# A change to a kernel

A Trainium2 kernel in raw Bass. Each change is traced through the code before it is run; then its result is given, and at the end why.

## The inputs

From the reference program:

~~~python
kernel_name = 'mk_conv_preact_d2_conv_nhwc768_r4_8ce5f4'
~~~

The reference program's inputs, by name, type and shape:

~~~text
x: float32 [1, 16, 16, 192]
L0_conv_w_qkv: float32 [576, 192]
L0_conv_b_qkv: float32 [576]
L0_conv_w_pool_q: float32 [3, 3, 1, 16]
L0_conv_w_pool_k: float32 [3, 3, 1, 16]
L0_conv_w_pool_v: float32 [3, 3, 1, 16]
L0_conv_g_q: float32 [16]
L0_conv_b_q: float32 [16]
L0_conv_g_k: float32 [16]
L0_conv_b_k: float32 [16]
L0_conv_g_v: float32 [16]
L0_conv_b_v: float32 [16]
L0_conv_rel_pos_h: float32 [127, 16]
L0_conv_rel_pos_w: float32 [127, 16]
L0_conv_w_proj: float32 [192, 192]
L0_conv_b_proj: float32 [192]
L1_conv_qkv_w: float32 [192, 576]
L1_conv_qkv_b: float32 [576]
L1_conv_FacTu_w: float32 [192, 16]
L1_conv_q_facts_w: float32 [16, 16]
L1_conv_v_facts_w: float32 [16, 16]
L1_conv_FacTv_w: float32 [16, 192]
L1_conv_rel_pos_h: float32 [95, 16]
L1_conv_rel_pos_w: float32 [95, 16]
L1_conv_proj_w: float32 [192, 192]
L1_conv_proj_b: float32 [192]
~~~

## The kernel

This version passes the check below. Parts that the changes do not touch are left out, as marked.

~~~python
from contextlib import ExitStack
import concourse.bass as bass
from concourse import mybir
F32 = mybir.dt.float32
F32R = mybir.dt.float32r
ALU = mybir.AluOpType
ACT = mybir.ActivationFunctionType
AXX = mybir.AxisListType.X
SIDE = 16
TOK = SIDE * SIDE
DIM = 192
HEADS = 12
HD = DIM // HEADS
HALF = DIM // 2
GROUP = 6
QT = TOK // 128
HG = HEADS // 4
PAIRS = HEADS // 2
PARITY = (slice(0, 64), slice(64, 128))
REL = 2 * SIDE - 1
PADDED = SIDE + 2
TAPS = 9
EPS = 1e-5
D_SPLIT = 5
A, B, D, C, E = range(5)
PARTS = {
# ... lines 27 to 32 left out
ROWS = {A: 128, B: 128, D: 128, C: 128, E: 64}
ID0, CEN0, AVG0, SUM0 = 0, 128, 256, 384
STACK0, STACKC0 = SUM0 + 128, SUM0 + 192
NCST = STACKC0 + 64
ROUNDS = (TAPS + 1) // 2
# ... lines 38 to 40 left out
MASK = 63
GRP0 = 65
YB0 = GRP0 + HALF
NVEC = YB0 + 2
def q_place(h):
    return (A, h) if h < 8 else (D, h - 8)
def k_place(h):
    return (B, h) if h < 8 else (D, h - 4)
def attention_blocks(nc, x_t, w_qkv0, w_qkv1, consts, hots, vectors, neg_hot, rel, lora, biases, v_bias1, w_proj, out_t):
    with ExitStack() as ctx:
        def sb(name, shape, dt=F32):
            return ctx.enter_context(nc.sbuf_tensor(name, shape, dt))
        def sem(name):
            return ctx.enter_context(nc.semaphore(name))
        def sems(name):
            return [sem(f"{name}_{b}") for b in range(2)]
        xs = [sb(f"x_{i}", [HALF + 1, 2, TOK]) for i in range(2)]
# ... lines 58 to 67 left out
        w1 = sb("w1", [HALF, 2, 3 * DIM])
# ... lines 69 to 77 left out
        lo_w = sb("lo_w", [64, 2 * DIM + 64])
        add_w = sb("add_w", [HALF + 1, 2, HALF])
        lo_t = sb("lo_t", [64, DIM])
# ... lines 81 to 84 left out
        warm = sb("warm", [128, 128], mybir.dt.bfloat16)
# ... lines 86 to 111 left out
        bank = [ctx.enter_context(nc.psum_tensor(f"bank{i}", [128, 512], F32)) for i in range(8)]
        ring = [bank[1], bank[4], bank[6], bank[0]]
        key_banks = [bank[2], bank[3], bank[2], bank[3]] * 2 + [bank[2], bank[3], bank[4], bank[0]]
        pick_banks = {(0, 0): (bank[6], bank[0]), (0, 1): (bank[2],), (0, 2): (bank[5], bank[5]),
                      (1, 0): (bank[6], bank[0]), (1, 1): (bank[5], bank[3]), (1, 2): (bank[5], bank[5])}
        mt_ps = bank[2][0:66, 0:TOK]
        y_ps = [bank[7][0:HALF, 0:TOK], bank[6][0:HALF, 0:TOK]]
        rows_ps = [bank[7][:, 0:DIM], bank[6][:, 0:DIM]]
        o_ps = [bank[i][:, 0:TOK] for i in (5, 1, 5)]
        sum_ps = [bank[i][:, 0:TOK] for i in (5, 1, 3)]
        qkv_ps = [bank[i][:, 0:TOK] for i in range(5)]
        qkv1_ps = [bank[i][:, 0:TOK] for i in (0, 3, 2)]
        cen_ps = {t: bank[i][:, 0:TOK] for t, i in ((A, 0), (B, 2), (D, 5), (C, 7), (E, 7))}
        acc_ps = {A: (bank[6], bank[7]), C: (bank[7], bank[3])}
        var_ps = {t: bank[i][:, c:c + TOK] for t, i, c in ((A, 1, 0), (B, 1, 0), (D, 5, TOK), (C, 7, TOK), (E, 7, TOK))}
        turn_ps, group_ps, v_ps = {C: bank[7], E: bank[7]}, bank[4][0:HALF], bank[7]
        ident = cst[:, ID0:ID0 + 128]
        centre = cst[:, CEN0:CEN0 + 128]
        average = cst[:, AVG0:AVG0 + 128]
        group_avg = vec[0:HALF, GRP0:GRP0 + HALF]
        sum_sel = cst[:, SUM0:SUM0 + 128]
        ident_stack = cst[:, STACK0:STACK0 + 64]
        centre_stack = cst[:, STACKC0:STACKC0 + 64]
        d_x = sems("d_x")
        d_w0, d_wv, d_cst, d_vec, d_w1 = map(sem, ("d_w0", "d_wv", "d_cst", "d_vec", "d_w1"))
        d_nhot, d_rel, d_lora, d_vb, d_wp = map(sem, ("d_nhot", "d_rel", "d_lora", "d_vb", "d_wp"))
        d_hot = sem("d_hot")
        d_bias = sem("d_bias")
        add_set = sem("add_set")
        x_ones = sem("x_ones")
        d_out = sem("d_out")
        warm_set = sem("warm_set")
        zeroed = sem("zeroed")
        mx_zeroed = sem("mx_zeroed")
# ... lines 146 to 154 left out
        lora_t = sem("lora_t")
        lora_c = sem("lora_c")
        lora_w = sem("lora_w")
        w1_set = sem("w1_set")
# ... lines 159 to 167 left out
        logged = sem("logged")
        rstd_set = sem("rstd_set")
        scaled = sem("scaled")
        full_set = sem("full_set")
        v_turned = sem("v_turned")
        gn_stat, gn_mom, gn_in = map(sems, ("gn_stat", "gn_mom", "gn_in"))
# ... lines 174 to 178 left out
        hi_set, lo_set = sems("hi_set"), sems("lo_set")
        picked = sems("picked")
        moved_q, moved_k = sems("moved_q"), sems("moved_k")
# ... lines 182 to 191 left out
        keyed = sems("keyed")
        exped = sems("exped")
        weighed = sems("weighed")
        o_copied = sems("o_copied")
        summed = sems("summed")
        s_logged, s_rec = sems("s_logged"), sems("s_rec")
        normed = sems("normed")
        y_done = sems("y_done")
        x_set = sem("x_set")
        out_ready = sems("out_ready")
        order0 = [A, B, D, C, E]
        order1 = [A, B, D]
        cen_order = [A, B, D, C, E]
        n_cen = {t: i + 1 for i, t in enumerate(cen_order)}
        place3 = {A: 0, B: 1, D: 2}
        n_padded = {t: i + 1 for i, t in enumerate(order0)}
        def unit_rel_dst(g, r, low):
            return r2[64 * r + 32 * low:64 * r + 32 * low + 32, 2 * g:2 * g + 2, :]
        pick_order = [[(0, 0), (0, 1), (1, 0), (2, 0), (2, 1)],
                      [(0, 0), (0, 1), (1, 0), (1, 1), (2, 0), (2, 1)]]
        def n_picked(b, g, n):
            return pick_order[b].index((g, n)) + 1
        def n_moved_k(b, g):
            return sum((k, 1) in pick_order[b] for k in range(g + 1))
        def ring_bank(g, n):
            return ring[(6 * g + n) % 4]
        def unit_rel_src(g, r):
            return ring_bank(g, r)[0:32, :].rearrange("p (n j) -> p j n", j=2)
        lora_ps = [bank[i][0:HALF, 0:2 * DIM].rearrange("p (t n) -> p t n", t=2) for i in (5, 5)]
        block = ctx.enter_context(nc.Block())
        @block.sync
        def _(sp):
            sp.dma_start(xs[0][0:HALF, 0, :], x_t[0:HALF, :]).then_inc(d_x[0], 16)
            sp.dma_start(w0[:, :, 0:2 * DIM], w_qkv0.rearrange("(t p) n -> p t n", p=HALF)[:, :, 0:2 * DIM]).then_inc(d_w0, 16)
            sp.dma_start(w0[:, :, 2 * DIM:], w_qkv0.rearrange("(t p) n -> p t n", p=HALF)[:, :, 2 * DIM:]).then_inc(d_wv, 16)
            sp.dma_start(relt[:], rel).then_inc(d_rel, 16)
            sp.dma_start(w1[:], w_qkv1.rearrange("(t p) n -> p t n", p=HALF)).then_inc(d_w1, 16)
            sp.dma_start(vb1[:], v_bias1).then_inc(d_vb, 16)
            sp.dma_start(add_w[HALF:HALF + 1].rearrange("p t n -> p (t n)"), biases).then_inc(d_bias, 16)
            sp.wait_ge(lo_set[0], 2)
            for j in range(2):
                t, i = k_place(4 + 2 * j)
                for k, part in enumerate((hi, lo, hi, lo)):
                    sp.dma_start(k2[k:128:4, 2 + j, :].bitcast(F32),
                                 part[16 * i:16 * i + 32, place3[t], :].bitcast(F32)).then_inc(k_rows, 16)
            sp.wait_ge(full_set, n_cen[A])
            sp.wait_ge(mx_zeroed, 3)
            for h in range(8):
                sp.dma_start(q_res[32 * (h % 4):32 * (h % 4) + HD, h // 4, :], full[HD * h:HD * h + HD, A, :]).then_inc(q_own, 16)
            sp.wait_ge(full_set, n_cen[D])
            for n in range(8):
                first = 32 * (n % 4) + HD + 1
                sp.dma_start(q_res[first:first + 8, n // 4, :], full[8 * n:8 * n + 8, D, :]).then_inc(q_own, 16)
            for q in range(QT):
                sp.wait_ge(out_ready[q], 1)
                sp.dma_start(out_t[q * 128:(q + 1) * 128, :], rows_out[:, q, :]).then_inc(d_out, 16)
            sp.wait_ge(d_out, 32)
        @block.gpsimd
        def _(pool):
            pool.memset(warm[:], 0.0).then_inc(warm_set, 1)
            pool.memset(pad[:], 0.0).then_inc(zeroed, 1)
            pool.memset(rel_w[:, 0::2, :, 16:32].bitcast(F32), 0.0)
            pool.memset(rel_w[:, 1::2, :, 0:16].bitcast(F32), 0.0).then_inc(rel_zeroed, 1)
            pool.memset(pick[:].bitcast(F32), 0.0).then_inc(zeroed, 1)
            pool.memset(ones[:], 1.0)
            pool.memset(va[:], 0.0).then_inc(zeroed, 1)
            pool.wait_ge(zeroed, 3)
            pool.memset(va[:, :, :, HD:HD + 1], 1.0).then_inc(ones_set, 1)
            pool.wait_ge(id_set, 2)
            pool.dma_start(hot2[:], hots).then_inc(d_hot, 16)
            pool.memset(mx[:].bitcast(F32), 0.0).then_inc(mx_zeroed, 1)
            pool.memset(mt[:].bitcast(F32), 0.0).then_inc(mx_zeroed, 1)
            pool.memset(q_res[:], 0.0).then_inc(mx_zeroed, 1)
            pool.wait_ge(d_cst, 16)
            ident_two = bass.AP(ident.tensor, ident.offset, [[ident.ap[0][0], HALF], [0, 2], [1, HALF]])
            pool.tensor_copy(add_w[0:HALF], ident_two).then_inc(add_set, 1)
            pool.wait_ge(add_set, 1)
            pool.wait_ge(rel_split, 1)
            pool.wait_ge(mx_zeroed, 2)
            def windows(b):
                for k in (2 * b, 2 * b + 1):
                    row = relt_s[:, k, 0:1]
                    src = bass.AP(row.tensor, row.offset, [list(row.ap[0]), [1, SIDE], [1, SIDE]])
                    first = 16 * (k % 2)
                    pool.tensor_scalar(rel_w[:, k, :, first:first + 16], src, HD ** 0.5, None, ALU.mult).then_inc(rel_set, 1)
            windows(0)
            def convolve_pool(t, s, first, taps_before, sums_before):
                r = ROWS[t]
                acc = conv_p[0:r, s, :]
                for i, k in enumerate(range(first, TAPS)):
                    src = pad[0:r, t, k // 3:k // 3 + SIDE, k % 3:k % 3 + SIDE]
                    w = vec[0:r, TAP0 + 9 * t + k:TAP0 + 9 * t + k + 1]
                    if i == 0:
                        pool.tensor_scalar(acc.rearrange("p (a c) -> p a c", a=SIDE), src, w, None, ALU.mult).then_inc(p_sum, 1)
                    else:
                        if i >= 3:
                            pool.wait_ge(p_sum, sums_before + i - 1)
                        tap = tap_p[0:r, i % 2, :]
                        pool.tensor_scalar(tap.rearrange("p (a c) -> p a c", a=SIDE), src, w, None, ALU.mult).then_inc(p_tap, 1)
                        pool.wait_ge(p_tap, taps_before + i)
                        pool.wait_ge(p_sum, sums_before + i)
                        pool.tensor_tensor(acc, acc, tap, ALU.add).then_inc(p_sum, 1)
            pool.wait_ge(rel_set, 2)
            pool.wait_ge(padded, n_padded[D])
            convolve_pool(D, 0, D_SPLIT, 0, 0)
            pool.wait_ge(padded, n_padded[E])
            pool.wait_ge(p_sum, TAPS - D_SPLIT)
            convolve_pool(E, 1, 0, TAPS - D_SPLIT - 1, TAPS - D_SPLIT)
            pool.wait_ge(p_sum, 2 * TAPS - D_SPLIT)
            windows(1)
        @block.scalar
        def _(act):
            act.preload_act_table_set("natural_log_exp_and_others")
            act.dma_start(xs[0][0:HALF, 1, :], x_t[HALF:DIM, :]).then_inc(d_x[1], 16)
            act.dma_start(vec[:], vectors).then_inc(d_vec, 16)
            act.dma_start(cst[:], consts).then_inc(d_cst, 16)
            act.dma_start(lo_w[:], lora).then_inc(d_lora, 16)
            act.dma_start(nhot[:], neg_hot).then_inc(d_nhot, 16)
            act.dma_start(wp[:], w_proj).then_inc(d_wp, 16)
            def group_rstd(b):
                act.wait_ge(gn_var[b], 1)
                act.activation(glog[:], gvar[:], ACT.Ln).then_inc(gn_log[b], 1)
                act.wait_ge(gn_log[b], 1)
                act.activation(grstd[:], glog[:], ACT.Exp, scale=-0.5).then_inc(gn_rstd[b], 1)
            def tile_stats(t):
                r, n = ROWS[t], n_cen[t]
                act.wait_ge(centred, n)
                act.activation(sq[0:r, t, :], cen_ps[t][0:r], ACT.Square).then_inc(squared, 1)
            def tile_rstd(t):
                r, n = ROWS[t], n_cen[t]
                act.wait_ge(varied, n)
                act.activation(lnl[0:r, t, :], var_ps[t][0:r], ACT.Ln, bias=vec[0:r, MASK + 1:MASK + 2]).then_inc(logged, 1)
                act.wait_ge(logged, n)
                act.activation(rstd[0:r, t, :], lnl[0:r, t, :], ACT.Exp, scale=-0.5).then_inc(rstd_set, 1)
            def move_q(b, g):
                act.wait_ge(picked[b], n_picked(b, g, 0))
                act.activation(q2[:, 2 * g:2 * g + 2, :], pick_banks[b, g][0][:, :].rearrange("p (j n) -> p j n", j=2),
                               ACT.Copy).then_inc(moved_q[b], 1)
            def move_k(b, g):
                act.wait_ge(picked[b], n_picked(b, g, 1))
                act.activation(k2[:, 2 * g:2 * g + 2, :], pick_banks[b, g][1][:, :].rearrange("p (j n) -> p j n", j=2),
                               ACT.Copy).then_inc(moved_k[b], 1)
            def rel_high(b, g, r):
                act.wait_ge(rel_done[b], 2 * g + r + 1)
                act.activation(unit_rel_dst(g, r, 0), unit_rel_src(g, r), ACT.Copy).then_inc(rel_h[b], 1)
            def copy_maxima(b, g):
                act.wait_ge(max_t[b], g + 1)
                if b == 0 and g == 0:
                    act.wait_ge(mx_zeroed, 2)
                act.activation(mt[0:66, g, :], mt_ps, ACT.Copy).then_inc(max_c[b], 1)
            def exponentials(b, h):
                act.wait_ge(keyed[b], h + 1)
                act.activation(pt[:, h, :, :], key_banks[h][:, :].rearrange("p (k n) -> p k n", k=QT),
                               ACT.Exp, scale=HD ** -0.5).then_inc(exped[b], 1)
            def o_copy(b, g):
                act.wait_ge(weighed[b], g + 1)
                act.activation(os_[:, g, :], o_ps[g], ACT.Copy).then_inc(o_copied[b], 1)
            def group_tail(b, g):
                act.wait_ge(summed[b], g + 1)
                act.activation(slog[:, g, :], sum_ps[g], ACT.Ln).then_inc(s_logged[b], 1)
                act.wait_ge(s_logged[b], g + 1)
                act.activation(srec[:, g, :], slog[:, g, :], ACT.Exp, scale=-1.0).then_inc(s_rec[b], 1)
            def first_stage(b, between={}):
                move_q(b, 0)
                if 0 in between:
                    between[0]()
                rel_high(b, 0, 0)
                rel_high(b, 0, 1)
                move_k(b, 0)
            def stage(b, s, between={}):
                g = s - 1
                rel_high(b, s, 0)
                copy_maxima(b, g)
                rel_high(b, s, 1)
                if 0 in between:
                    between[0]()
                exponentials(b, 4 * g)
                exponentials(b, 4 * g + 1)
                if g >= 1:
                    o_copy(b, g - 1)
                if 1 in between:
                    between[1]()
                exponentials(b, 4 * g + 2)
                if 2 in between:
                    between[2]()
                exponentials(b, 4 * g + 3)
                if 3 in between:
                    between[3]()
            def last_stage(b):
                group_tail(b, HG - 3)
                copy_maxima(b, HG - 1)
                o_copy(b, HG - 2)
                if b == 0:
                    tile_rstd(E)
                exponentials(b, 4 * (HG - 1))
                exponentials(b, 4 * (HG - 1) + 1)
                exponentials(b, 4 * (HG - 1) + 2)
                exponentials(b, 4 * (HG - 1) + 3)
                if b == 0:
                    v_to_tokens_e()
                group_tail(b, HG - 2)
                group_tail(b, HG - 1)
            def copy_lora():
                act.wait_ge(lora_t, 1)
                act.activation(lo_t[:], bank[5][0:64, 0:DIM], ACT.Copy).then_inc(lora_c, 1)
            def set_picks(*versions):
                act.wait_ge(zeroed, 2)
                idv = ident.rearrange("p (i c) -> p i c", i=8)
                for v, copies in versions:
                    for k in copies:
                        act.activation(pick[:, v, :, k:64:4], idv, ACT.Copy).then_inc(picks_set, 1)
            def pad_tile(i):
                t = order0[i]
                r = ROWS[t]
                act.wait_ge(projected[0], i + 1)
                act.wait_ge(d_vec, 16)
                act.activation(pad[0:r, t, 1:1 + SIDE, 1:1 + SIDE],
                               qkv_ps[i][0:r].rearrange("p (a c) -> p a c", a=SIDE), ACT.Identity,
                               bias=vec[0:r, BQKV0 + t:BQKV0 + t + 1]).then_inc(padded, 1)
            def q_tap_matrices():
                act.wait_ge(d_cst, 16)
                for k in range(TAPS):
                    act.activation(taps_m[:, 0, k, :], ident_stack, ACT.Copy,
                                   scale=vec[:, TAP0 + 9 * A + k:TAP0 + 9 * A + k + 1]).then_inc(qtaps_set, 1)
            def halves(t):
                for r in range(2):
                    act.wait_ge(convolved, 2 * (A, C).index(t) + r + 1)
                    act.activation(conv_q[:, r, :], acc_ps[t][r][:, 0:TOK], ACT.Copy).then_inc(halves_out, 1)
            def high(t):
                act.wait_ge(full_set, n_cen[t])
                act.activation(hi[:, place3[t], :], full[:, t, :], ACT.Copy).then_inc(hi_set[0], 1)
            def v_to_tokens_e():
                act.wait_ge(v_turned, 2)
                act.wait_ge(ones_set, 1)
                act.activation(va[:, :, 8:12, 0:HD],
                               turn_ps[E][:, 0:QT * HD * 4].rearrange("p (q h c) -> p q h c", q=QT, c=HD), ACT.Copy).then_inc(v_set[0], 1)
            group_rstd(0)
            act.wait_ge(d_vec, 16)
            q_tap_matrices()
            act.wait_ge(zeroed, 1)
            pad_tile(0)
            pad_tile(1)
            set_picks((0, (0, 1)), (1, (2, 3)), (2, (0, 2)), (3, (1, 3)))
            halves(A)
            pad_tile(2)
            tile_stats(A)
            pad_tile(3)
            tile_rstd(A)
            tile_stats(B)
            copy_lora()
            high(A)
            tile_rstd(B)
            pad_tile(4)
            def b_and_c():
                high(B)
                halves(C)
            first_stage(0, {0: b_and_c})
            move_q(0, 1)
            tile_stats(D)
            tile_stats(C)
            tile_rstd(D)
            def q_and_c():
                move_q(0, 2)
                tile_rstd(C)
            stage(0, 1, {0: lambda: high(D), 1: q_and_c})
            stage(0, 2, {3: lambda: tile_stats(E)})
            last_stage(0)
            group_rstd(1)
            def high1(t):
                i = order1.index(t)
                act.wait_ge(projected[1], i + 1)
                act.activation(hi[:, place3[t], :], qkv1_ps[i], ACT.Identity,
                               bias=vec[:, BQKV1 + place3[t]:BQKV1 + place3[t] + 1]).then_inc(hi_set[1], 1)
            high1(A)
            high1(B)
            first_stage(1)
            move_q(1, 1)
            move_k(1, 1)
            high1(D)
            stage(1, 1, {0: lambda: move_q(1, 2)})
            stage(1, 2)
            last_stage(1)
            act.wait_ge(y_done[1], 2)
            act.activation(rows_out[:, 1, :], rows_ps[1], ACT.Copy).then_inc(out_ready[1], 1)
        @block.vector
        def _(dve):
            def stream(b, t):
                return xs[b][0:HALF, t, :]
            def group_norm_in(b):
                for t in range(2):
                    if b == 0:
                        dve.wait_ge(d_x[t], 16)
                    if b == 1:
                        dve.wait_ge(y_done[0], t + 1)
                        dve.scalar_tensor_tensor(out=stream(1, t), in0=y_ps[t], scalar=vec[0:HALF, YB0 + t:YB0 + t + 1],
                                                 in1=stream(0, t), op0=ALU.add, op1=ALU.add).then_inc(x_set, 1)
                        dve.wait_ge(x_set, t + 1)
                    dve.bn_stats(stats[:, t, :], stream(b, t)).then_inc(gn_stat[b], 1)
                    if b == 1:
                        dve.wait_ge(gn_stat[b], t + 1)
                        dve.bn_aggr(mom[:, t, :], stats[:, t, :]).then_inc(gn_mom[b], 1)
                for t in range(2):
                    if b == 0:
                        dve.wait_ge(gn_stat[b], t + 1)
                        dve.bn_aggr(mom[:, t, :], stats[:, t, :]).then_inc(gn_mom[b], 1)
                dve.wait_ge(gn_mom[b], 2)
                dve.tensor_tensor(sums[:], mom[:, :, 0], mom[:, :, 0], ALU.mult).then_inc(gn_in[b], 1)
                if b == 1:
                    add_lora(0)
# ... lines 501 to 512 left out
            def normalise(t):
                r, n = ROWS[t], n_cen[t]
                dve.wait_ge(rstd_set, n)
                dve.tensor_tensor(nrm[0:r, t, :], cen_ps[t][0:r], rstd[0:r, t, :], ALU.mult).then_inc(scaled, 1)
                dve.wait_ge(scaled, n)
                dve.tensor_scalar(full[0:r, t, :], nrm[0:r, t, :], vec[0:r, LNG0 + t:LNG0 + t + 1],
                                  vec[0:r, LNB0 + t:LNB0 + t + 1], ALU.mult, ALU.add).then_inc(full_set, 1)
            def move_k(b, g):
                dve.wait_ge(picked[b], n_picked(b, g, 1))
                dve.tensor_copy(k2[:, 2 * g:2 * g + 2, :], pick_banks[b, g][1][:, :].rearrange("p (j n) -> p j n", j=2)).then_inc(moved_k[b], 1)
            def rel_low(b, g, r):
                dve.wait_ge(rel_h[b], 2 * g + r + 1)
                dve.tensor_tensor(unit_rel_dst(g, r, 1), unit_rel_src(g, r), unit_rel_dst(g, r, 0).bitcast(F32),
                                  ALU.subtract).then_inc(rel_l[b], 1)
            def maximum(b, h):
                dve.wait_ge(scored[b], h + 1)
                if b == 0 and h == 0:
                    dve.wait_ge(mx_zeroed, 1)
                dve.tensor_reduce(mx[:, h // 4, :, 64 * (h % 2) + h % 4 // 2], ring_bank(h // 4, 2 + h % 4)[:, :].rearrange("p (q n) -> p q n", q=QT),
                                  AXX, ALU.max).then_inc(maxed[b], 1)
            def o_norm(b, g):
# ... lines 534 to 542 left out
                else:
                    scaled_o.then_inc(normed[b], 1)
            def stage(b, s, between={}):
                rel_low(b, s, 0)
                if 2 in between:
                    between[2]()
                rel_low(b, s, 1)
                if 0 in between:
                    between[0]()
                maximum(b, 4 * s)
                maximum(b, 4 * s + 1)
                if 1 in between:
                    between[1]()
                maximum(b, 4 * s + 2)
                maximum(b, 4 * s + 3)
            dve.memset(xs[1][HALF:HALF + 1], 1.0).then_inc(x_ones, 1)
            group_norm_in(0)
            group_norm_out(0)
            dve.wait_ge(d_cst, 16)
            dve.wait_ge(d_vec, 16)
            for k in range(TAPS):
                dve.tensor_scalar(taps_m[:, 1, k, :], ident_stack, vec[:, TAP0 + 9 * C + k:TAP0 + 9 * C + k + 1], None,
# ... lines 565 to 586 left out
            def add_lora(k):
                dve.wait_ge(d_w1, 16)
                dve.wait_ge(lora_w, k + 1)
                for_w = w1[:, :, 2 * DIM * k:2 * DIM * k + DIM]
                dve.tensor_tensor(for_w, lora_ps[k], for_w, ALU.add).then_inc(w1_set, 1)
            def low(t):
                i = place3[t]
                dve.wait_ge(hi_set[0], i + 1)
                dve.tensor_tensor(lo[:, i, :], full[:, t, :], hi[:, i, :].bitcast(F32), ALU.subtract).then_inc(lo_set[0], 1)
            dve.wait_ge(d_nhot, 16)
            dve.tensor_copy(ident_r[:], ident).then_inc(id_set, 1)
# ... lines 598 to 603 left out
            def k_in():
                normalise(B)
                taps(D, 3, 4)
                low(B)
            def v_to_tokens():
                dve.wait_ge(ones_set, 1)
                dve.wait_ge(v_turned, 1)
                dve.tensor_copy(va[:, :, 0:8, 0:HD],
                                turn_ps[C][:, 0:QT * HD * 8].rearrange("p (q h c) -> p q h c", q=QT, c=HD)).then_inc(v_set[0], 1)
# ... lines 613 to 629 left out
            def low1(t):
                i = order1.index(t)
                dve.wait_ge(hi_set[1], i + 1)
                dve.scalar_tensor_tensor(out=lo[:, place3[t], :], in0=qkv1_ps[i],
                                         scalar=vec[:, BQKV1 + place3[t]:BQKV1 + place3[t] + 1],
                                         in1=hi[:, place3[t], :].bitcast(F32), op0=ALU.add, op1=ALU.subtract).then_inc(lo_set[1], 1)
            def v_in():
                dve.wait_ge(d_vb, 16)
                dve.wait_ge(v_proj, 1)
                for q in range(QT):
                    dve.tensor_tensor(va[:, q, :, 0:HD],
                                      v_ps[:, q * DIM:(q + 1) * DIM].rearrange("p (h c) -> p h c", h=HEADS),
                                      vb1[:].rearrange("p (h c) -> p h c", h=HEADS), ALU.add).then_inc(v_set[1], 1)
            low1(A)
            low1(B)
            stage(1, 0)
            low1(D)
            v_in()
            stage(1, 1)
            move_k(1, 2)
            stage(1, 2)
            o_norm(1, HG - 3)
            o_norm(1, HG - 2)
            o_norm(1, HG - 1)
            dve.wait_ge(y_done[1], 1)
            dve.tensor_copy(rows_out[:, 0, :], rows_ps[0]).then_inc(out_ready[0], 1)
        @block.tensor
        def _(pe):
            warm_row = warm[:, 0:1]
            warm_again = bass.AP(warm_row.tensor, warm_row.offset, [list(warm_row.ap[0]), [0, 4], [1, 128]])
            def warm_up(n, to=bank[6]):
                for _ in range(n):
                    pe.matmul(to[:, :], warm[:], warm_again, start=True, stop=True)
            def group_sums(b):
                pe.wait_ge(gn_in[b], 1)
                if b == 0:
                    pe.wait_ge(d_vec, 16)
                pe.matmul(group_ps[:, 0:4], group_avg, mom[:].rearrange("p t k -> p (t k)"), start=True, stop=False)
                pe.matmul(group_ps[:, 1:4:2], group_avg, sums[:], start=False, stop=True).then_inc(gn_sum[b], 1)
            def project(b, i, t, w):
                for n, (p, col, width) in enumerate(PARTS[t]):
                    for k in range(2):
                        if i == 0:
                            pe.wait_ge(xn_set[b], k + 1)
                            if b == 1:
                                pe.wait_ge(w1_set, 1)
                        mm = pe.matmul((qkv_ps if b == 0 else qkv1_ps)[i][p:p + width, :], w[:, k, col:col + width], xn[:, k, :],
                                       start=(k == 0), stop=(k == 1))
                mm.then_inc(projected[b], 1)
            def convolve(t, v, first, last):
                if first == 0:
                    pe.wait_ge(padded, n_padded[t])
                    if t == C:
                        pe.wait_ge(halves_out, 2)
                        pe.wait_ge(padded, n_padded[C])
                for k in range(2 * first, min(2 * last, TAPS)):
                    pe.wait_ge(vtaps_set if v else qtaps_set, k + 1)
                    out = PARITY[k % 2]
                    for r, rows in enumerate(PARITY):
                        mm = pe.matmul(acc_ps[t][r][out, 0:TOK], taps_m[rows, v, k, :],
                                       pad[rows, t, k // 3:k // 3 + SIDE, k % 3:k % 3 + SIDE],
                                       start=(k < 2), stop=(k >= TAPS - 2), skip_group_check=True)
                        if k == TAPS - 1:
                            mm.then_inc(convolved, 1)
            def centre_halves(t):
                for r, rows in enumerate(PARITY):
                    pe.wait_ge(halves_out, 2 * (A, C).index(t) + r + 1)
                    mm = pe.matmul(cen_ps[t][rows], centre_stack, conv_q[:, r, :], start=True, stop=True)
                mm.then_inc(centred, 1)
            def variance(t):
                r = ROWS[t]
                pe.wait_ge(squared, n_cen[t])
                pe.matmul(var_ps[t][0:r, :], average[0:r, 0:r], sq[0:r, t, :], start=True, stop=True).then_inc(varied, 1)
            def centre_tile(t):
                r = ROWS[t]
                if t == B:
                    pe.wait_ge(conv_step[0], TAPS)
                    pe.wait_ge(padded, n_padded[D])
                    parts = [conv[:, 0, :]]
                elif t == D:
                    pe.wait_ge(full_set, n_cen[A])
                    pe.wait_ge(lora_c, 1)
                    pe.wait_ge(conv_step[1], D_SPLIT + 1)
                    parts = [conv[:, 1, :]]
                else:
                    pe.wait_ge(p_sum, 2 * TAPS - D_SPLIT)
                    pe.wait_ge(v_set[0], 1)
                    parts = [conv_p[0:64, 1, :]]
                for n, part in enumerate(parts):
                    mm = pe.matmul(cen_ps[t][0:r], centre[0:r, 0:r], part, start=(n == 0), stop=(n == len(parts) - 1))
                mm.then_inc(centred, 1)
            def turn(t):
                r = ROWS[t]
                pe.wait_ge(full_set, n_cen[t])
                for q in range(QT):
                    mm = pe.transpose(turn_ps[t][:, q * r:(q + 1) * r], full[0:r, t, q * 128:(q + 1) * 128],
                                      ident[0:r, 0:r])
                mm.then_inc(v_turned, 1)
            def ring_free(b, g, n):
                if n < 4:
                    g, n = g - 1, n + 2
                else:
                    n -= 4
                if g < 0:
                    if n >= 4:
                        pe.wait_ge((moved_q, moved_k)[n - 4][b], 1)
                elif n < 2:
                    pe.wait_ge(rel_l[b], 2 * g + n + 1)
                else:
                    pe.wait_ge(maxed[b], 4 * g + n - 1)
            def pick_unit(b, g, n):
                place, v = ((q_place, 0), (k_place, 2))[n]
                if (b, g) != (1, 1):
                    pe.wait_ge(lo_set[b], 3 if g == 2 else n + 1)
                    pe.wait_ge(picks_set, 8)
                if g == 2:
                    if b == 0:
                        pe.wait_ge(full_set, n_cen[D])
                    if b == 1 and n == 0:
                        pe.wait_ge(moved_q[b], 2)
                    if n == 1:
                        pe.wait_ge(moved_q[b], 3)
                for j in range(2):
                    t, i = place(4 * g + 2 * j)
                    dst = pick_banks[b, g][n][:, j * TOK:(j + 1) * TOK]
                    pe.matmul(dst, pick[:, v, i:i + 2, :], hi[:, place3[t], :], start=True, stop=False)
                    mm = pe.matmul(dst, pick[:, v + 1, i:i + 2, :], lo[:, place3[t], :], start=False, stop=True)
                mm.then_inc(picked[b], 1)
            def rel_units(b, g):
                pe.wait_ge(moved_q[b], g + 1)
                if g == 0:
                    pe.wait_ge(rel_set, 2 * b + 2)
                ring_free(b, g, 0)
                ring_free(b, g, 1)
                if b == 0 and g == 0:
                    pe.wait_ge(padded, 5)
                heads = [q2[rows, 2 * g:2 * g + 2, :].rearrange("p j (y x) -> p y x j", x=SIDE) for rows in PARITY]
                out = [ring_bank(g, r)[:, :].rearrange("p (y x j) -> p y x j", j=2, x=SIDE) for r in range(2)]
                for y in range(SIDE):
                    for r, rows in enumerate(PARITY):
                        pe.matmul(out[r][0:32, y], rel_w[rows, 2 * b, SIDE - 1 - y, :], heads[r][:, y],
                                  start=(y == 0), stop=False, skip_group_check=True)
                for x in range(SIDE):
                    for r, rows in enumerate(PARITY):
                        mm = pe.matmul(out[r][0:32, :, x], rel_w[rows, 2 * b + 1, SIDE - 1 - x, :], heads[r][:, :, x],
                                       start=False, stop=True, skip_group_check=True)
                        if x == SIDE - 1:
                            mm.then_inc(rel_done[b], 1)
            def score_pair(b, g, j):
                pair = 2 * g + j
                if j == 0:
                    pe.wait_ge(rel_l[b], 2 * g + 2)
                    if (g, 1) in pick_order[b]:
                        pe.wait_ge(moved_k[b], n_moved_k(b, g))
                    else:
                        pe.wait_ge(k_rows, 8 * 16)
# ... lines 786 to 788 left out
                for q in range(QT):
                    cols = slice(q * 128, q * 128 + 128)
                    for part in range(2):
                        for r, rows in enumerate(PARITY):
                            mm = pe.matmul(ring_bank(g, 2 + 2 * j + r)[:, q * TOK:(q + 1) * TOK], (q2, r2)[part][rows, pair, cols],
                                           hot2[rows, :] if part else k2[rows, pair, :], start=(part == 0), stop=(part == 1))
                            if q == QT - 1 and part == 1:
                                mm.then_inc(scored[b], 1)
            def turn_maxima(b, g):
                pe.wait_ge(maxed[b], 4 * g + 4)
                if b == 0 and g == 0:
                    pe.wait_ge(id_set, 2)
                if b == 1 and g == 0:
                    pe.wait_ge(lo_set[1], 3)
                    pe.wait_ge(moved_k[1], 2)
                if g >= 1:
                    pe.wait_ge(exped[b], 4 * g - 1)
                for q in range(QT):
                    mm = pe.matmul(mt_ps[:, q * 128:(q + 1) * 128], mx[:, g, q, :], ident_r[:],
                                   start=True, stop=True)
                mm.then_inc(max_t[b], 1)
            def pair_by_key(b, g, j):
                pair, h = 2 * g + j, 4 * g + 2 * j
                if j == 0:
                    pe.wait_ge(max_c[b], g + 1)
                if h >= 1 and (g, j) != (HG - 1, 1):
                    pe.wait_ge(exped[b], h)
                for k in range(QT):
                    cols = slice(k * 128, k * 128 + 128)
                    for part in range(3):
                        for r, rows in enumerate(PARITY):
                            weights = (k2[rows, pair, cols], hot2[rows, cols], nhot_r[rows, j, :])[part]
                            moving = (q2[rows, pair, :], r2[rows, pair, :], mt[rows, g, :])[part]
                            mm = pe.matmul(key_banks[h + r][:, k * TOK:(k + 1) * TOK], weights, moving,
                                           start=(part == 0), stop=(part == 2))
                            if k == QT - 1 and part == 2:
                                mm.then_inc(keyed[b], 1)
            def weigh(b, g):
                pe.wait_ge(exped[b], 4 * g + 4)
                pe.wait_ge(v_set[b], 1 if b == 0 and g < HG - 1 else 2)
                if g == 0:
                    pe.wait_ge(moved_k[b], n_moved_k(b, HG - 1))
                if g == HG - 1:
                    pe.wait_ge(s_logged[b], 1)
                for k in range(QT):
                    for j in range(4):
                        mm = pe.matmul(o_ps[g][32 * j:32 * j + 32, :], va[:, k, 4 * g + j, :], pt[:, 4 * g + j, k, :],
                                       start=(k == 0), stop=(k == QT - 1), skip_group_check=True)
                mm.then_inc(weighed[b], 1)
            def spread_sums(b, g):
                pe.wait_ge(o_copied[b], g + 1)
                pe.matmul(sum_ps[g], sum_sel, os_[:, g, :], start=True, stop=True).then_inc(summed[b], 1)
            first_y = [[True, True]]
            def onto_y(b, t, weights, moving, stop=False):
                mm = pe.matmul(y_ps[t], weights, moving, start=first_y[b][t], stop=stop, skip_group_check=True)
                first_y[b][t] = False
                return mm
            def out_project(b, g, t):
                pe.wait_ge(normed[b], g + 1)
                pe.wait_ge(d_wp, 16)
                if b == 0 and g == 0:
                    if t == 0:
                        pe.wait_ge(v_set[0], 2)
                    else:
                        pe.wait_ge(maxed[0], 4 * (HG - 1) + 1)
                if b == 0:
                    mm = onto_y(b, t, wp[:, b, g, t * HALF:(t + 1) * HALF], on[:, g, :], stop=(g == HG - 1))
                else:
                    mm = pe.matmul(rows_ps[t], on[:, g, t * 128:(t + 1) * 128], wp[:, b, g, :], start=False,
                                   stop=(g == HG - 1), skip_group_check=True)
                if g == HG - 1:
                    mm.then_inc(y_done[b], 1)
            def direct_sums(b, g):
                pe.wait_ge(exped[b], 4 * g + 4)
                pe.wait_ge(zeroed, 3)
                for k in range(QT):
                    for j in range(4):
                        mm = pe.matmul(sum_ps[g][32 * j:32 * j + 32, :], ones[:, 0:32], pt[:, 4 * g + j, k, :],
                                       start=(k == 0), stop=(k == QT - 1), skip_group_check=True)
                mm.then_inc(summed[b], 1)
            def first_stage(b, between={}):
                pick_unit(b, 0, 0)
                if 0 in between:
                    between[0]()
                rel_units(b, 0)
                pick_unit(b, 0, 1)
                if b == 0:
                    pick_unit(0, 1, 0)
                if 1 in between:
                    between[1]()
                score_pair(b, 0, 0)
                score_pair(b, 0, 1)
                if 2 in between:
                    between[2]()
            def stage(b, s, between={}):
                g = s - 1
                rel_units(b, s)
                if 0 in between:
                    between[0]()
                turn_maxima(b, g)
                if 1 in between:
                    between[1]()
                pair_by_key(b, g, 0)
                if 2 in between:
                    between[2]()
                score_pair(b, s, 0)
                score_pair(b, s, 1)
                if 3 in between:
                    between[3]()
                pair_by_key(b, g, 1)
                if 4 in between:
                    between[4]()
                if g >= 1:
                    spread_sums(b, g - 1)
                if 5 in between:
                    between[5]()
            def add_input(t):
                pe.wait_ge(add_set, 1)
                pe.wait_ge(d_bias, 16)
                pe.wait_ge(x_ones, 1)
                pe.wait_ge(x_set, 2)
                pe.wait_ge(v_set[1], 2)
                if t == 1:
                    pe.wait_ge(maxed[1], 4 * (HG - 1) + 1)
                for n in range(2):
                    pe.matmul(rows_ps[t][:, n * HALF:(n + 1) * HALF], xs[1][:, n, t * 128:(t + 1) * 128],
                              add_w[:, n, :], start=(n == 0), stop=False, skip_group_check=True)
            def last_stage(b):
                g = HG - 1
                if b == 1:
                    add_input(1)
                turn_maxima(b, g)
                weigh(b, g - 1)
                if b == 0:
                    variance(E)
                pair_by_key(b, g, 0)
                pair_by_key(b, g, 1)
                spread_sums(b, g - 1)
                if b == 0:
                    turn(E)
                out_project(b, 0, 1)
                if b == 1:
                    out_project(b, 0, 0)
                direct_sums(b, g)
                weigh(b, g)
                if b == 0:
                    out_project(b, 0, 0)
                    out_project(b, 1, 0)
                    out_project(b, 2, 0)
                    out_project(b, 1, 1)
                else:
                    out_project(b, 1, 0)
                    out_project(b, 1, 1)
                    out_project(b, 2, 0)
                out_project(b, 2, 1)
            def lora_first():
                pe.wait_ge(d_lora, 16)
                for k in range(2):
                    mm = pe.matmul(bank[5][32 * k:32 * k + 32, 0:DIM], lo_w[0:16, 2 * DIM + 32 * k:2 * DIM + 32 * k + 32],
                                   lo_w[0:16, 0:DIM], start=True, stop=True, skip_group_check=True)
                mm.then_inc(lora_t, 1)
            def lora_second(k):
                pe.wait_ge(lora_c, 1)
                if k == 1:
                    pe.wait_ge(w1_set, 1)
                for t in range(2):
                    rows = slice(32 * k, 32 * k + 16)
                    mm = pe.matmul(lora_ps[k][:, t, :], lo_t[rows, t * HALF:(t + 1) * HALF], lo_w[rows, DIM:2 * DIM],
                                   start=True, stop=True)
                mm.then_inc(lora_w, 1)
            pe.wait_ge(warm_set, 1)
            warm_up(9)
            group_sums(0)
            warm_up(4)
            lora_first()
            warm_up(1)
            pe.wait_ge(d_w0, 16)
            project(0, 0, A, w0)
            project(0, 1, B, w0)
            convolve(A, 0, 0, ROUNDS)
            project(0, 2, D, w0)
            centre_halves(A)
            pe.wait_ge(d_wv, 16)
            project(0, 3, C, w0)
            variance(A)
            centre_tile(B)
            project(0, 4, E, w0)
            variance(B)
            def turn_c():
                turn(C)
                warm_up(2, bank[6])
            def ring_and_warm():
                ring_free(0, 2, 0)
                warm_up(1, bank[1])
            def d_and_c():
                centre_tile(D)
                centre_halves(C)
            def squares():
                variance(D)
                variance(C)
            convolve(C, 1, 0, 3)
            first_stage(0, {0: lambda: convolve(C, 1, 3, ROUNDS), 1: d_and_c, 2: squares})
            stage(0, 1, {3: lambda: pick_unit(0, 2, 0), 4: ring_and_warm})
            stage(0, 2, {1: lambda: pick_unit(0, 2, 1), 2: turn_c, 3: lambda: weigh(0, 0), 5: lambda: centre_tile(E)})
            last_stage(0)
            lora_second(0)
            warm_up(2, bank[2])
            group_sums(1)
            lora_second(1)
            warm_up(3, bank[2])
            project(1, 0, A, w1)
            project(1, 1, B, w1)
            def project_v(q):
                pe.wait_ge(w1_set, 2)
                for k in range(2):
                    mm = pe.matmul(v_ps[:, q * DIM:(q + 1) * DIM], xn[:, k, q * 128:(q + 1) * 128],
                                   w1[:, k, 2 * DIM:3 * DIM], start=(k == 0), stop=(k == 1))
                if q == 1:
                    mm.then_inc(v_proj, 1)
            def second_picks():
                project_v(1)
                pick_unit(1, 1, 0)
                pick_unit(1, 1, 1)
            def last_q():
                pick_unit(1, 2, 0)
            def last_k():
                pick_unit(1, 2, 1)
                add_input(0)
            first_stage(1, {0: lambda: project_v(0), 1: second_picks, 2: lambda: project(1, 2, D, w1)})
            stage(1, 1, {1: last_q, 4: last_k})
            stage(1, 2, {1: lambda: weigh(1, 0)})
            last_stage(1)
def shape_constants(np):
    cst = np.zeros((128, NCST), np.float32)
    r = np.arange(128)
    same = (r[:, None] // HD == r[None, :] // HD).astype(np.float32) / HD
    cst[:, ID0:ID0 + 128] = np.eye(128, dtype=np.float32)
    cst[:, CEN0:CEN0 + 128] = np.eye(128, dtype=np.float32) - same
# ... lines 1027 to 1031 left out
    cst[:, STACK0:STACK0 + 64] = np.tile(cst[:64, ID0:ID0 + 64], (2, 1))
    cst[:, STACKC0:STACKC0 + 64] = np.tile(cst[:64, CEN0:CEN0 + 64], (2, 1))
# ... lines 1034 to 1043 left out
def kernel(**inputs):
# ... lines 1045 to 1050 left out
    for t, parts in PARTS.items():
        for n, (p, col, width) in enumerate(parts):
# ... lines 1053 to 1055 left out
            vec[p:p + width, TAP0 + 9 * t:TAP0 + 9 * t + TAPS] = np.tile(taps.T, (rep, 1))
            vec[p:p + width, BQKV0 + t] = a["L0_conv_b_qkv"][col:col + width]
            vec[p:p + width, LNG0 + t] = np.tile(a[f"L0_conv_g_{name}"], rep)
            vec[p:p + width, LNB0 + t] = np.tile(a[f"L0_conv_b_{name}"], rep)
# ... lines 1060 to 1064 left out
    for k, name in enumerate(("L0_conv_rel_pos_h", "L0_conv_rel_pos_w", "L1_conv_rel_pos_h", "L1_conv_rel_pos_w")):
        rel[:, k] = np.tile(np.repeat(a[name][REL - 1::-1].T, 4, axis=0), (2, 1))
# ... lines 1067 to 1089 left out
    args = [nc.dram_tensor(k, v.shape, F32, kind="ExternalInput").ap() for k, v in arrays.items()]
    out = nc.dram_tensor("out_t", (TOK, DIM), F32, kind="ExternalOutput").ap()
# ... lines 1092 to 1096 left out
~~~

## The check

Each version is built for the chip and then run in the instruction-level simulator with its race detector on. The run must end, and the outputs must be finite and agree with the reference within bounds. A version can fail by a data race, a semaphore race, a deadlock, NaN or inf, wrong values, a read of memory that it has not written, or a refusal by the build. The simulator fills memory that was never written with NaN and refuses most reads of bytes that still belong to an earlier tile.

## Change 1, to the kernel above

~~~diff
--- before.py
+++ after.py
@@ -120,7 +120,7 @@
         o_ps = [bank[i][:, 0:TOK] for i in (5, 1, 5)]
         sum_ps = [bank[i][:, 0:TOK] for i in (5, 1, 3)]
         qkv_ps = [bank[i][:, 0:TOK] for i in range(5)]
-        qkv1_ps = [bank[i][:, 0:TOK] for i in (0, 3, 2)]
+        qkv1_ps = [bank[i][:, 0:TOK] for i in (0, 3, 3)]
         cen_ps = {t: bank[i][:, 0:TOK] for t, i in ((A, 0), (B, 2), (D, 5), (C, 7), (E, 7))}
         acc_ps = {A: (bank[6], bank[7]), C: (bank[7], bank[3])}
         var_ps = {t: bank[i][:, c:c + TOK] for t, i, c in ((A, 1, 0), (B, 1, 0), (D, 5, TOK), (C, 7, TOK), (E, 7, TOK))}
@@ -132,8 +132,7 @@
         sum_sel = cst[:, SUM0:SUM0 + 128]
         ident_stack = cst[:, STACK0:STACK0 + 64]
         centre_stack = cst[:, STACKC0:STACKC0 + 64]
-        d_x = sems("d_x")
-        d_w0, d_wv, d_cst, d_vec, d_w1 = map(sem, ("d_w0", "d_wv", "d_cst", "d_vec", "d_w1"))
+        d_x, d_w0, d_wv, d_cst, d_vec, d_w1 = map(sem, ("d_x", "d_w0", "d_wv", "d_cst", "d_vec", "d_w1"))
         d_nhot, d_rel, d_lora, d_vb, d_wp = map(sem, ("d_nhot", "d_rel", "d_lora", "d_vb", "d_wp"))
         d_hot = sem("d_hot")
         d_bias = sem("d_bias")
@@ -221,7 +220,7 @@
         block = ctx.enter_context(nc.Block())
         @block.sync
         def _(sp):
-            sp.dma_start(xs[0][0:HALF, 0, :], x_t[0:HALF, :]).then_inc(d_x[0], 16)
+            sp.dma_start(xs[0][0:HALF], x_t.rearrange("(t p) n -> p t n", p=HALF)).then_inc(d_x, 16)
             sp.dma_start(w0[:, :, 0:2 * DIM], w_qkv0.rearrange("(t p) n -> p t n", p=HALF)[:, :, 0:2 * DIM]).then_inc(d_w0, 16)
             sp.dma_start(w0[:, :, 2 * DIM:], w_qkv0.rearrange("(t p) n -> p t n", p=HALF)[:, :, 2 * DIM:]).then_inc(d_wv, 16)
             sp.dma_start(relt[:], rel).then_inc(d_rel, 16)
@@ -302,7 +301,6 @@
         @block.scalar
         def _(act):
             act.preload_act_table_set("natural_log_exp_and_others")
-            act.dma_start(xs[0][0:HALF, 1, :], x_t[HALF:DIM, :]).then_inc(d_x[1], 16)
             act.dma_start(vec[:], vectors).then_inc(d_vec, 16)
             act.dma_start(cst[:], consts).then_inc(d_cst, 16)
             act.dma_start(lo_w[:], lora).then_inc(d_lora, 16)
@@ -393,7 +391,7 @@
                 group_tail(b, HG - 1)
             def copy_lora():
                 act.wait_ge(lora_t, 1)
-                act.activation(lo_t[:], bank[5][0:64, 0:DIM], ACT.Copy).then_inc(lora_c, 1)
+                act.activation(lo_t[:], bank[5][0:64, TOK:TOK + DIM], ACT.Copy).then_inc(lora_c, 1)
             def set_picks(*versions):
                 act.wait_ge(zeroed, 2)
                 idv = ident.rearrange("p (i c) -> p i c", i=8)
@@ -438,7 +436,6 @@
             pad_tile(3)
             tile_rstd(A)
             tile_stats(B)
-            copy_lora()
             high(A)
             tile_rstd(B)
             pad_tile(4)
@@ -451,6 +448,7 @@
             tile_stats(C)
             tile_rstd(D)
             def q_and_c():
+                copy_lora()
                 move_q(0, 2)
                 tile_rstd(C)
             stage(0, 1, {0: lambda: high(D), 1: q_and_c})
@@ -478,9 +476,9 @@
             def stream(b, t):
                 return xs[b][0:HALF, t, :]
             def group_norm_in(b):
+                if b == 0:
+                    dve.wait_ge(d_x, 16)
                 for t in range(2):
-                    if b == 0:
-                        dve.wait_ge(d_x[t], 16)
                     if b == 1:
                         dve.wait_ge(y_done[0], t + 1)
                         dve.scalar_tensor_tensor(out=stream(1, t), in0=y_ps[t], scalar=vec[0:HALF, YB0 + t:YB0 + t + 1],
@@ -661,10 +659,11 @@
                 for _ in range(n):
                     pe.matmul(to[:, :], warm[:], warm_again, start=True, stop=True)
             def group_sums(b):
-                pe.wait_ge(gn_in[b], 1)
+                pe.wait_ge(gn_mom[b], 2)
                 if b == 0:
                     pe.wait_ge(d_vec, 16)
                 pe.matmul(group_ps[:, 0:4], group_avg, mom[:].rearrange("p t k -> p (t k)"), start=True, stop=False)
+                pe.wait_ge(gn_in[b], 1)
                 pe.matmul(group_ps[:, 1:4:2], group_avg, sums[:], start=False, stop=True).then_inc(gn_sum[b], 1)
             def project(b, i, t, w):
                 for n, (p, col, width) in enumerate(PARTS[t]):
@@ -708,7 +707,6 @@
                     parts = [conv[:, 0, :]]
                 elif t == D:
                     pe.wait_ge(full_set, n_cen[A])
-                    pe.wait_ge(lora_c, 1)
                     pe.wait_ge(conv_step[1], D_SPLIT + 1)
                     parts = [conv[:, 1, :]]
                 else:
@@ -745,6 +743,7 @@
                 if g == 2:
                     if b == 0:
                         pe.wait_ge(full_set, n_cen[D])
+                        pe.wait_ge(lora_c, 1)
                     if b == 1 and n == 0:
                         pe.wait_ge(moved_q[b], 2)
                     if n == 1:
@@ -799,7 +798,6 @@
                 if b == 0 and g == 0:
                     pe.wait_ge(id_set, 2)
                 if b == 1 and g == 0:
-                    pe.wait_ge(lo_set[1], 3)
                     pe.wait_ge(moved_k[1], 2)
                 if g >= 1:
                     pe.wait_ge(exped[b], 4 * g - 1)
@@ -811,6 +809,8 @@
                 pair, h = 2 * g + j, 4 * g + 2 * j
                 if j == 0:
                     pe.wait_ge(max_c[b], g + 1)
+                    if b == 1 and g == 0:
+                        pe.wait_ge(lo_set[1], 3)
                 if h >= 1 and (g, j) != (HG - 1, 1):
                     pe.wait_ge(exped[b], h)
                 for k in range(QT):
@@ -943,8 +943,9 @@
                 out_project(b, 2, 1)
             def lora_first():
                 pe.wait_ge(d_lora, 16)
+                pe.wait_ge(scaled, n_cen[D])
                 for k in range(2):
-                    mm = pe.matmul(bank[5][32 * k:32 * k + 32, 0:DIM], lo_w[0:16, 2 * DIM + 32 * k:2 * DIM + 32 * k + 32],
+                    mm = pe.matmul(bank[5][32 * k:32 * k + 32, TOK:TOK + DIM], lo_w[0:16, 2 * DIM + 32 * k:2 * DIM + 32 * k + 32],
                                    lo_w[0:16, 0:DIM], start=True, stop=True, skip_group_check=True)
                 mm.then_inc(lora_t, 1)
             def lora_second(k):
@@ -960,8 +961,8 @@
             warm_up(9)
             group_sums(0)
             warm_up(4)
-            lora_first()
-            warm_up(1)
+            for _ in range(3):
+                pe.matmul(bank[6][:, 0:128], warm[:], warm[:], start=True, stop=True)
             pe.wait_ge(d_w0, 16)
             project(0, 0, A, w0)
             project(0, 1, B, w0)
@@ -988,7 +989,7 @@
                 variance(C)
             convolve(C, 1, 0, 3)
             first_stage(0, {0: lambda: convolve(C, 1, 3, ROUNDS), 1: d_and_c, 2: squares})
-            stage(0, 1, {3: lambda: pick_unit(0, 2, 0), 4: ring_and_warm})
+            stage(0, 1, {1: lora_first, 3: lambda: pick_unit(0, 2, 0), 4: ring_and_warm})
             stage(0, 2, {1: lambda: pick_unit(0, 2, 1), 2: turn_c, 3: lambda: weigh(0, 0), 5: lambda: centre_tile(E)})
             last_stage(0)
             lora_second(0)
@@ -1009,12 +1010,15 @@
                 project_v(1)
                 pick_unit(1, 1, 0)
                 pick_unit(1, 1, 1)
+            def third_tile():
+                pe.wait_ge(moved_k[1], 2)
+                project(1, 2, D, w1)
             def last_q():
                 pick_unit(1, 2, 0)
             def last_k():
                 pick_unit(1, 2, 1)
                 add_input(0)
-            first_stage(1, {0: lambda: project_v(0), 1: second_picks, 2: lambda: project(1, 2, D, w1)})
+            first_stage(1, {0: lambda: project_v(0), 1: second_picks, 2: third_tile})
             stage(1, 1, {1: last_q, 4: last_k})
             stage(1, 2, {1: lambda: weigh(1, 0)})
             last_stage(1)
~~~

### Trace

1. Hunks in order.
 - `qkv1_ps` third entry goes from bank 2 to bank 3.
 - `d_x` becomes one semaphore. One SP DMA fills `xs[0][0:HALF]`, the ACT DMA goes, and DVE waits `d_x` 16 once.
 - `copy_lora` reads bank 5 columns 256:448. Its call moves from after `tile_stats(B)` into `q_and_c`.
 - `group_sums` waits `gn_mom[b]` 2, then `gn_in[b]` 1 before its second matmul.
 - `centre_tile(D)` loses its `lora_c` wait; `pick_unit` with g=2, b=0 gains it.
 - `turn_maxima(1,0)` loses `lo_set[1]` 3; `pair_by_key(1,0,0)` gains it.
 - `lora_first` gains `scaled` 3, writes bank 5 columns 256:448 and moves into `stage(0,1)` slot 1.
 - Three 128-column matmuls into bank 6 replace `lora_first` and one warm-up.
 - `third_tile` waits `moved_k[1]` 2 before `project(1,2,D,w1)`.

2. Input load. `x_t` has DIM=192 rows of TOK=256. `"(t p) n -> p t n"` with p=96 gives [96,2,256], the shape of `xs[0][0:HALF]`. Tile t receives rows 96t to 96t+95, as the two old DMAs gave. One increment of 16 and one wait of 16 cover both t. The Trainium skill (DMA page) says only the full 16 means all data landed, and the wait is for 16. Nothing else increments `d_x`. The shape and count agree, and `bn_stats` follows the wait on DVE.

3. `group_sums`. Can PE read `mom` half-written? `gn_mom[b]` rises once per `bn_aggr`, at t=0 and t=1, so 2 means both rows are in. The next printed DVE instruction, `sums`, only reads `mom`. The second matmul reads `sums` after `gn_in` 1, the increment attached to its writer. Its columns 1 and 3 were set by the first matmul with `start=True`, and no PE instruction comes between. For b=1, bank 4 was last a key bank, h=10; `weigh(0,2)` already waited `exped[0]` 12. The earlier start touches nothing live.

4. Bank 5 early on. With `lora_first` gone from the head, who uses bank 5 before `centre_tile(D)`? `qkv_ps` uses banks 0 to 4, `acc_ps` 3, 6 and 7, cen A and B banks 0 and 2, var A and B bank 1. The warm matmuls go to bank 6. Nobody, so the removed `lora_c` wait guarded only the moved read. That wait also implied ACT's `tile_stats(B)` was done, but bank 5 and `conv[:, 1, :]` have nothing to do with it; `conv_step[1]` still guards the operand.

5. `lora_first` at its new place: PE `stage(0,1)` runs `rel_units(0,1)`, `turn_maxima(0,0)`, `lora_first`, `pair_by_key(0,0,0)`. Bank 5 holds cen D in columns 0:256 and var D in 256:512. Are their readers done? ACT Square of cen D precedes `squared`, then the variance matmul, then `varied`, then ACT Ln of var D, then `logged`, then Exp and `rstd_set` 3. DVE's multiply waits `rstd_set` 3, reads cen D and increments `scaled`. The `scaled` wait inside `normalise` and n_cen (A=1, B=2, D=3) make 3 the D multiply. So `pe.wait_ge(scaled, 3)` follows every reader of the bank, which also meets the skill's PSUM rule of guarding by bank and quadrant rather than by address. The two matmuls write rows 0:32 and 32:64 of columns 256:448; weights `lo_w[0:16, 384+32k:416+32k]` end at 448, the tile's width. 448 is below 512, so one bank holds the output.

6. Is there a cycle on `scaled` 3? ACT's `tile_rstd(D)` stands before `stage(0,1)`, needing `variance(D)` from `squares`, at the end of PE's `first_stage(0)`. Both are upstream of `lora_first`. On DVE the call of `normalise(D)` stands in a left-out range. If it came after `maximum(0,4)`, PE would wait on DVE while DVE waited for `score_pair(0,1)`, which PE issues after `lora_first`. The printed lines place no such call and DVE's stage has slots before the maxima. This remains the unseen part; no printed line shows a cycle.

7. `copy_lora` on ACT: `rel_high(0,1,0)`, `copy_maxima(0,0)`, `rel_high(0,1,1)`, `high(D)`, `exponentials(0,0)`, `(0,1)`, then `q_and_c`. It waits `lora_t` 1, issued by PE before `pair_by_key(0,0,0)`, so it is already met by `keyed` 2. PE then runs `score_pair(0,1,*)`, and `pick_unit(0,2,0)` waits `lora_c` 1. ACT reaches `lora_c` before `move_q(0,2)`, which waits that pick. Reversed, this would be a cycle; in the printed order it is not. Does `exponentials(0,1)` need anything after the pick? `keyed` 2 comes from `pair_by_key(0,0,0)`, ahead of it on PE. Closed.

8. After the copy, `pick_unit(0,2,0)` overwrites bank 5 only past `lora_c`, and the later `weigh(0,0)` is behind it on PE. `lo_t` is first read in `lora_second(0)`, after its own `lora_c` wait. `d_lora` is still waited in `lora_first`. All 64 rows read by the copy were written.

9. Warm matmuls: bf16 128 by 128 both sides, 128 columns into bank 6, after `warm_set`. `convolve(A)` starts the bank afresh later on the same engine. No reader sits there.

10. Bank 3 in block 1. B is projected there; `low1(B)` is its last reader. `pick_unit(1,1,1)` skips the lo wait, but `pick_unit(1,0,1)` before it on PE waited `lo_set[1]` 2. It then writes bank 3 with K, read by ACT's `move_k(1,1)`. Does D overwrite that? `moved_k[1]` counts `move_k(1,0)` as 1 and `move_k(1,1)` as 2, both on ACT with the second waiting `picked[1]` 4. `third_tile` waits 2, so K has been copied out.

11. Does waiting there hang? PE has issued `pick_unit(1,1,1)` in `second_picks` and both score pairs before `third_tile`. ACT's path to count 2 is `rel_high(1,0,*)`, `move_k(1,0)`, `move_q(1,1)`, `move_k(1,1)`, needing `rel_done` 2 and `picked` 4 only. `high1(D)` follows them. No cycle.

12. The moved `lo_set[1]` 3. `turn_maxima(1,0)` writes bank 2, which no longer holds D; its last block 1 users are PE warm-ups, after `exped[0]` 12. The next write of bank 3 is `key_banks[1]` in `pair_by_key(1,0,0)`, behind `lo_set[1]` 3. `low1(D)` runs after `hi_set[1]` 3, so that count covers both the ACT and DVE reads. `last_q` in slot 1, before it, waits the same value. DVE reaches `low1(D)` after `stage(1,0)`, whose scores PE issued earlier.

13. Weighing. No printed fault was found. The riskiest new access is the `lora_first` write over bank 5, closed by `pe.wait_ge(scaled, n_cen[D])` on one side and the `lora_c` wait in `pick_unit` on the other. The residual risk is a deadlock through the unseen position of `normalise(D)` on DVE. The forecast is a pass.

Verdict before the run: it passes the check (chance of passing: 86 in 100).

### Result

The version passed the check. It also gave the right result on a Trainium2 chip.

## Why change 1 passed

A near version failed with a data race:

~~~text
PsumBankConflict: PSUM bank conflict (core 0): PE WRITE(bank5) and the earlier DVE READ(bank5) both use PSUM bank 5, partitions 0-31, and nothing orders them: the earlier instruction is DVE instruction #52 and engine PE is only synchronized with DVE instructions through #51.
Prior Instruction I-515 : DVE TensorTensor wait:S[rstd_set]>=3 out=[dt.float32@nrm_set+512:[[1280, 128], [1, 256]]] in=[dt.float32@bank5_set:[[512, 128], [1, 256]], dt.float32@rstd_set+512:[[1280, 128], [1, 256]]] op=AluOpType.mult  update:S[scaled]++1
[cut]
~~~

From that version to this one:

~~~diff
--- before.py
+++ after.py
@@ -744,9 +744,9 @@
                     if b == 0:
                         pe.wait_ge(full_set, n_cen[D])
+                        pe.wait_ge(lora_c, 1)
                     if b == 1 and n == 0:
                         pe.wait_ge(moved_q[b], 2)
                     if n == 1:
                         pe.wait_ge(moved_q[b], 3)
-                        pe.wait_ge(lora_c, 1)
                 for j in range(2):
                     t, i = place(4 * g + 2 * j)
@@ -944,5 +944,5 @@
             def lora_first():
                 pe.wait_ge(d_lora, 16)
-                pe.wait_ge(logged, n_cen[D])
+                pe.wait_ge(scaled, n_cen[D])
                 for k in range(2):
                     mm = pe.matmul(bank[5][32 * k:32 * k + 32, TOK:TOK + DIM], lo_w[0:16, 2 * DIM + 32 * k:2 * DIM + 32 * k + 32],
~~~

The riskiest place is bank 5 in block 0. `lora_first` now writes columns 256:448 of that bank while it has just held D's centred tile (columns 0:256) and D's variance (256:512). DVE's multiply in `normalise` reads `cen_ps[D]` from the same bank and partitions. The columns differ, but the message's rule, and the Trainium skill's PSUM page, go by bank and partitions, not by address.

`pe.wait_ge(scaled, n_cen[D])` keeps it right: `scaled` is incremented by that multiply itself, so its third increment follows the last read of the bank.

The near version waited `logged`, which only shows that ACT's Ln had read the variance. Its message names the pair: a PE write of bank 5 against DVE #52, which waits `rstd_set` 3, reads `bank5` and updates `scaled`. PE was ordered only through #51.

The near version also had the `lora_c` wait under `if n == 1:`, so `pick_unit(0,2,0)`, which writes all of bank 5, came before any `lora_c` wait on PE. Likely this would race ACT's `copy_lora` read; no run shows it. Under `if b == 0:` the wait precedes both g=2 picks.

The trace in hindsight. The forecast was right. Step 5 decided it: it follows cen D and var D to their last readers and ends at `scaled` 3, the very pair the near version's message names. Step 8 closes the copy against the later pick.

In step 10, "`low1(B)` is its last reader" speaks of B's tile and holds; bank 3 later takes K and then D, which steps 10 to 12 cover.

Step 6 rested on left-out lines, the place of `normalise(D)` on DVE. The run settles that doubt: no deadlock.

To carry over. When a write moves into a PSUM bank whose other columns still hold a live tile on the same partitions, list every other engine that reads or writes any column of that bank there and wait on an increment that follows the last access of each, not on an earlier stage of the same chain.
